# A change to a kernel

A Trainium2 kernel in raw Bass. Each change is traced through the code before it is run; then its result is given, and at the end why.

## The inputs

From the reference program:

~~~python
kernel_name = 'mk_perceiver_d1_seqx_r8_22f2fb'
~~~

The reference program's inputs, by name, type and shape:

~~~text
x: float32 [4, 128, 128]
ctx_1024: float32 [4, 2048, 128]
mask_Bx1xSxS2_if1: int32 [4, 1, 128, 2048]
L0_xattn_Wq: float32 [128, 128]
L0_xattn_bq: float32 [128]
L0_xattn_Wk: float32 [128, 128]
L0_xattn_bk: float32 [128]
L0_xattn_Wv: float32 [128, 128]
L0_xattn_bv: float32 [128]
L0_xattn_Wo: float32 [128, 128]
L0_xattn_bo: float32 [128]
L0_attn_wq: float32 [128, 128]
L0_attn_bq: float32 [128]
L0_attn_wk: float32 [128, 128]
L0_attn_bk: float32 [128]
L0_attn_wv: float32 [128, 128]
L0_attn_bv: float32 [128]
L0_ffn_W_exp: float32 [128, 512]
L0_ffn_b_exp: float32 [512]
L0_ffn_up_weights: float32 [9, 256, 2, 2]
L0_ffn_up_bias: float32 [512]
L0_ffn_down_weights: float32 [9, 256, 2, 2]
L0_ffn_W_con: float32 [512, 128]
L0_ffn_b_con: float32 [128]
L0_ffn_down_bias: float32 [128]
~~~

## The kernel

This version passes the check below. Parts that the changes do not touch are left out, as marked.

~~~python
from contextlib import ExitStack
import concourse.bass as bass
from concourse import mybir
F32 = mybir.dt.float32
BF16 = mybir.dt.bfloat16
I32 = mybir.dt.int32
ALU = mybir.AluOpType
ACT = mybir.ActivationFunctionType
AX = mybir.AxisListType
EPS = 1e-5
Q_PART = (0, 1, 2, 0, 1, 0)
K_PART = (0, 0, 0, 1, 1, 2)
SLOTS = len(Q_PART)
def perceiver_block(nc, x, ctx, mask, w_q, w_k, w_v, w_o, a_wqT, a_wkT, a_wvT, w_exp, b_exp, w_up,
                    up_bias, w_down, w_conT, bias_cols, bias_rows, out, q_scratch, q_full, row_scratch):
    B, S, D = x.shape
    KEYS = ctx.shape[1]
    H, DK = 16, 8
    KT = KEYS // 128
    PAIRS = H // 2
    G = B * PAIRS
    STEPS = KT // 2
    CHUNKS = KEYS // 512
    HID = w_exp.shape[1]
    HB = HID // 128
    STAGES = w_up.shape[0]
    ROWS = 16 * SLOTS
    MROWS = 3
    assert S == 128 and D == 128 and STEPS == 8 and CHUNKS == 4 and HB == 4
    with ExitStack() as es:
        def sb(name, shape, dt=F32):
            return es.enter_context(nc.sbuf_tensor(name, shape, dt))
        def psum(name, shape):
            return es.enter_context(nc.psum_tensor(name, shape, F32))
        def sem(name):
            return es.enter_context(nc.semaphore(name))
# ... lines 37 to 49 left out
        ident = sb("ident", [128, 128])
        identb = sb("identb", [128, 128], BF16)
        ones_rows = sb("ones_rows", [MROWS, KEYS // 2])
        cols = sb("cols", [128, 5])
        abq_s = sb("abq_s", [128, 1])
        rows = sb("rows", [128, 4, D])
        out_bias = sb("out_bias", [128, D])
        wq_sb, wk_sb, wv_sb, wo_sb = (sb(n, [128, D]) for n in ("wq_sb", "wk_sb", "wv_sb", "wo_sb"))
        aq_sb, ak_sb, av_sb = (sb(n, [128, D]) for n in ("aq_sb", "ak_sb", "av_sb"))
        ctx_sb = sb("ctx_sb", [128, KT, D])
        ctxT = sb("ctxT", [128, KEYS])
        kparts = sb("kparts", [128, 3, KEYS], BF16)
        krest = sb("krest", [128, 2, 512])
        kstack = sb("kstack", [128, 2, PAIRS, KEYS], BF16)
        qstack = sb("qstack", [128, B, PAIRS, 2 * S], BF16)
        vt = sb("vt", [128, 2, KT, H, DK + 1])
# ... lines 66 to 97 left out
        BLOCK = 32
        BLOCKS, INNER = HID // BLOCK, BLOCK.bit_length() - 1
# ... lines 100 to 118 left out
        ps_b = psum("ps_b", [128, 3, 512])
# ... lines 120 to 122 left out
        in_ctx = [sem(f"in_ctx{c}") for c in range(CHUNKS)]
# ... lines 124 to 131 left out
        dve = sem("dve_chain")
        pool = sem("pool_chain")
        act = sem("act_chain")
        consts = sem("consts")
        var_ready, rstd_ready, xn_ready, xnT_ps, xnT_ready, q_ps, qpair_ready = map(
            sem, ("var_ready", "rstd_ready", "xn_ready", "xnT_ps", "xnT_ready", "q_ps", "qpair_ready"))
        ctxT_ps, ctxT_ready, k_ps, k1_ready, k2_ready, k3_ready, v_ps, v_ready = map(
            sem, ("ctxT_ps", "ctxT_ready", "k_ps", "k1_ready", "k2_ready", "k3_ready", "v_ps", "v_ready"))
        a_ps, a_max, b_ps, p_ready, pv_done = map(sem, ("a_ps", "a_max", "b_ps", "p_ready", "pv_done"))
        negmax_ready, mparts_ready, m_ps, m_ready = map(sem, ("negmax_ready", "mparts_ready", "m_ps", "m_ready"))
        oT_ready, o_ps, osum_ready, att_ready, o_clear = map(sem, ("oT_ready", "o_ps", "osum_ready", "att_ready", "o_clear"))
        tail_ps, tail_sb, t_var, t_rs, t_xn_ready, s_max_ready, row_sums = map(
            sem, ("tail_ps", "tail_sb", "t_var", "t_rs", "t_xn_ready", "s_max_ready", "row_sums"))
        up_ready, up_b_ready, down_ready, up_ps, up_bps, up_bcol_ready, gelu_ready, dn_tps, w_dn_ready, dn_ps, y_ready = map(
# ... lines 146 to 154 left out
        def chain_of(eng, s):
            n = [0]
            def link(ins, wait=True):
                n[0] += 1
                ins.then_inc(s, 1)
                if wait:
                    eng.wait_ge(s, n[0])
            return link
        LAG = 2
        AHEAD = 2
        PREP = [(what, c) for c in range(CHUNKS) for what in ("turn", "k")] + [("v", c) for c in range(CHUNKS)]
        PREP_AT = {0: ("turn", 0), 2: ("turn", 1), 4: ("v", 0), 6: ("v", 1), 8: ("turn", 2), 14: ("turn", 3),
                   48: ("v", 2), 50: ("v", 3), 22: ("k", 0), 26: ("k", 1), 30: ("k", 2), 34: ("k", 3)}
        EARLY = {2: ("turn", 0), 3: ("turn", 1), 4: ("turn", 2), 5: ("turn", 3), 8: ("v", 0), 9: ("v", 1)}
        PREP_FIRST = {0: ("v", 2), 4: ("v", 3), 22: ("k", 0), 26: ("k", 1), 30: ("k", 2), 34: ("k", 3)}
        TAIL = ["turn_att", "project", "turn_x1", "qkv", "scores", "turn_p", "self_out", "turn_x2"]
        TAIL_AT = dict(zip((10, 12, 20, 38, 41, 44, 46, 54), TAIL))
        FFN_AT = {50: ("ffn", 0, "bias", 0), 52: ("ffn", 0, "down", 0)}
        def misc_task(g, k):
            b, p = divmod(g, PAIRS)
            at = STEPS * p + k
            prep_at = PREP_AT if b else PREP_FIRST
            if b + 1 < B and at in prep_at:
                return ("prep", b + 1) + prep_at[at]
            if b > 0 and at in TAIL_AT:
                return "tail", b - 1, TAIL_AT[at], 0
            if b == B - 1:
                return FFN_AT.get(at)
            return None
        SEARCH_AT = (48, 53, 57, 60)
        def ahead(g, k):
            if g == 0:
                return [(AHEAD - 1) * STEPS + 2 * k, (AHEAD - 1) * STEPS + 2 * k + 1]
            return [STEPS * (g + AHEAD) + k] if g + AHEAD < G else []
        def at(g, k, step):
            return STEPS * (g % PAIRS) + k == step
        def read_of(task):
            kind, b, what, c = task
            if kind == "ffn":
                return (up_bcol_ready if what == "bias" else w_dn_ready), 1
            if kind == "prep":
                if what == "k" and b >= B:
                    return g_k_ready, CHUNKS * (b - B) + c + 1
                return {"turn": ctxT_ready, "k": k2_ready, "v": v_ready}[what], CHUNKS * b + c + 1
            return tail_sb, len(TAIL) * b + TAIL.index(what) + 1
        MISC = (ps_m[:], ps_b[:, 2, :])
        bank, before = {}, {}
        last = [(v_ready, CHUNKS), (v_ready, CHUNKS)]
        for t_ in ([("prep", 1) + early_ for early_ in EARLY.values()]
                   + [misc_task(g_, k_) for g_ in range(G) for k_ in range(STEPS)]):
# ... lines 205 to 207 left out
                last[bank[t_]] = read_of(t_)
        second_free = last[1]
        for t_ in ([("tail", B - 1, what_, 0) for what_ in TAIL]
                   + [t_ for b_ in range(B, 2 * B) for t_ in [("prep", b_) + prep_ for prep_ in PREP]
                      + [("tail", b_, what_, 0) for what_ in TAIL]]):
            bank[t_] = 0
            before[t_] = last[0] if t_[:3] != ("prep", B, PREP[0][0]) or t_[3] != PREP[0][1] else (y_ready, B)
            last[0] = read_of(t_)
        PHASES = ((0, 1), (1, B))
        WARM, KEEP = 16, 8
        K_BANK = (ps_a[:, 0, :], ps_a[:, 1, :], ps_o[:, 1, :], ps_b[:, 1, :])
        V_BANK = (ps_m[:], ps_b[:, 0, :], ps_b[:, 2, :], ps_m[:])
        def k_loaded(b, p):
            if p < PAIRS - 2:
                return k_in[p], 16 * SLOTS * (b + 1)
            return (k_in[p], 16 * SLOTS * b) if b else (k_in_pool[p - PAIRS + 2], 16 * SLOTS)
        FFN_PHASES = ((0, B - 1), (B - 1, B))
        DOWN_BANK = (ps_o[:, 0, :], ps_o[:, 1, :], ps_a[:, 1, :], ps_m[:])
        def up_bank(j):
            return ps_b[:, j, :] if j < 3 else ps_a[:, 0, :]
        def g_bank(c):
            return ps_a[:, c, :] if c < 2 else ps_b[:, c - 2, :]
        def masked(eng):
            eng.wait_ge(flag_ready, 1)
            return eng.If(eng.value_load(flag[:], min_val=0, max_val=1) == 1)
        block = es.enter_context(nc.Block())
        @block.sync
        def _(sp):
            sp.dma_start(x_sb[:, 0, :], x[0]).then_inc(in_x, 16)
            sp.dma_start(ctx_sb[:, 0:4, :], ctx[0, 0:512, :].rearrange("(t k) d -> k t d", k=128)).then_inc(in_ctx[0], 16)
            sp.dma_start(wq_sb[:], w_q).then_inc(in_wq, 16)
            sp.dma_start(x_sb[:, 1:B, :], x[1:B].rearrange("b s d -> s b d")).then_inc(in_x1, 16)
            sp.dma_start(wk_sb[:], w_k).then_inc(in_wk, 16)
            sp.dma_start(cols[:], bias_cols).then_inc(in_wk, 16)
            for c in range(1, CHUNKS):
                sp.dma_start(ctx_sb[:, 4 * c:4 * c + 4, :],
                             ctx[0, 512 * c:512 * c + 512, :].rearrange("(t k) d -> k t d", k=128)).then_inc(in_ctx[c], 16)
            sp.dma_start(wv_sb[:], w_v).then_inc(in_wv, 16)
            sp.wait_ge(consts, 3)
            for buf in range(2):
                sp.dma_start(kstack[ROWS:ROWS + MROWS, buf, :, :].bitcast(F32),
                             ones_rows[:].unsqueeze(1).broadcast_to([MROWS, PAIRS, KEYS // 2])).then_inc(ones_in, 16)
            def load_q(b):
                for s in range(SLOTS):
                    sp.dma_start(qstack[16 * s:16 * s + 16, b, :, :],
                                 q_scratch[:, Q_PART[s], b, :].rearrange("(p r) c -> r p c", r=16)).then_inc(q_in[b], 16)
            def load_k(b, p, slots=range(SLOTS)):
                for s in slots:
                    sp.dma_start(kstack[16 * s:16 * s + 16, b % 2, p, :],
                                 kparts[16 * p:16 * p + 16, K_PART[s], :]).then_inc(k_in[p], 16)
            def load_ctx(b, c):
                sp.wait_ge(ctxT_ps, CHUNKS * (b - 1) + c + 1)
                sp.dma_start(ctx_sb[:, 4 * c:4 * c + 4, :],
                             ctx[b % B, 512 * c:512 * c + 512, :].rearrange("(t k) d -> k t d", k=128)).then_inc(in_ctx[c], 16)
            sp.wait_ge(qpair_ready, 2)
            sp.dma_start(q_scratch[:, :, 0, :], qpair[:, :, 0, :, :].rearrange("p i h s -> p i (h s)")).then_inc(q_out0, 16)
            sp.wait_ge(q_out0, 16)
            load_q(0)
            sp.wait_ge(k1_ready, CHUNKS)
            load_k(0, 0, range(0, 3))
            sp.wait_ge(k2_ready, CHUNKS)
            load_k(0, 0, range(3, 5))
            sp.wait_ge(k3_ready, CHUNKS)
            load_k(0, 0, range(5, 6))
            for c in range(CHUNKS):
# ... lines 273 to 282 left out
            for b in range(1, B):
                load_q(b)
            for dst, src in ((wo_sb, w_o), (aq_sb, a_wqT), (ak_sb, a_wkT), (av_sb, a_wvT)):
                sp.dma_start(dst[:], src).then_inc(in_tail, 16)
            for b in range(1, B):
                if b + 1 < B:
                    for c in range(CHUNKS):
                        load_ctx(b + 1, c)
                sp.wait_ge(k3_ready, CHUNKS * (b + 1))
                for p in range(PAIRS):
                    if b >= 2:
                        sp.wait_ge(b_ps, STEPS * ((b - 2) * PAIRS + p + 1))
                    load_k(b, p)
            for b in range(B):
                sp.wait_ge(b_ps, STEPS * (PAIRS * (B - 1) + b))
                sp.dma_start(mask_sb[:, b, :], mask[b, 0]).then_inc(mask_in, 16)
            def store(turn):
                for b in range(B):
                    sp.wait_ge(y_ready, B * turn + b + 1)
                    sp.dma_start(out[b], y_sb[:, b, :]).then_inc(y_out, 16)
                sp.wait_ge(y_out, 16 * B * (turn + 1))
            store(0)
            with masked(sp):
                sp.dma_start(g_q, q_full).then_inc(g_in_q, 16)
                for b in range(B):
                    for c in range(CHUNKS):
                        load_ctx(B + b, c)
                    if b >= 1:
                        sp.wait_ge(g_mask_read, b)
                    sp.dma_start(g_mask.bitcast(I32), mask[b, 0]).then_inc(g_in_mask, 16)
                store(1)
        @block.gpsimd
        def _(gp):
            link = chain_of(gp, pool)
            link(nc.gpsimd.memset(ident[:], 0.0))
            link(nc.gpsimd.affine_select(out=ident[:], in_=ident[:], compare_op=ALU.not_equal, fill=1.0, base=0,
                                         pattern=[[-1, 128]], channel_multiplier=1))
            nc.gpsimd.tensor_copy(identb[:], ident[:]).then_inc(consts, 1)
            nc.gpsimd.memset(neg_half[:], -0.5).then_inc(consts, 1)
            nc.gpsimd.memset(ones_rows[:], 1.0019378662109375).then_inc(consts, 1)
# ... lines 323 to 328 left out
            def split_third(b, c):
                n = CHUNKS * b + c
                gp.wait_ge(k2_ready, n + 1)
                sl = slice(512 * c, 512 * c + 512)
                nc.gpsimd.tensor_tensor(kparts[:, 2, sl], krest[:, c % 2, :], kparts[:, 1, sl],
                                        ALU.subtract).then_inc(k3_ready, 1)
            def split_max(g):
                i = g % 2
                gp.wait_ge(negmax_ready, g + 1)
                if g >= 2:
                    gp.wait_ge(m_ps, g - 1)
                link(nc.gpsimd.tensor_copy(mparts[:, i, :, 0], negmax[:, i, :]))
                link(nc.gpsimd.tensor_tensor(mrest[:, i, :], negmax[:, i, :], mparts[:, i, :, 0], ALU.subtract))
                link(nc.gpsimd.tensor_copy(mparts[:, i, :, 1], mrest[:, i, :]))
                nc.gpsimd.tensor_tensor(mparts[:, i, :, 2], mrest[:, i, :], mparts[:, i, :, 1],
                                        ALU.subtract).then_inc(mparts_ready, 1)
            def load_stage(n):
                src = w_up[n] if n < STAGES else w_down[2 * STAGES - 1 - n]
                gp.dma_start(stage_w[:, n % 2, :], src.partition_broadcast(128)).then_inc(in_stage[n % 2], 16)
# ... lines 348 to 387 left out
            PARTS = [("blocks", 0)] + [("up", n) for n in range(INNER)]
# ... lines 389 to 391 left out
            def power(i):
                gp.wait_ge(t_var, i + 1)
                nc.gpsimd.tensor_tensor(t_rstd[:], t_mom[:, 1:2], neg_half[:, 0:1], ALU.pow).then_inc(t_rs, 1)
            def load_k(p):
                for s in range(SLOTS):
                    gp.dma_start(kstack[16 * s:16 * s + 16, 0, p, :],
                                 kparts[16 * p:16 * p + 16, K_PART[s], :]).then_inc(k_in_pool[p - PAIRS + 2], 16)
# ... lines 399 to 405 left out
            for g in range(G):
# ... lines 407 to 409 left out
                if g == 0:
                    gp.dma_start(up_y[:, 0, :], w_exp).then_inc(in_ffn, 16)
                    gp.dma_start(down_y[:, STAGES % 2, :], w_conT).then_inc(in_ffn, 16)
                    gp.dma_start(block_y[:, 0, :], b_exp.rearrange("o (p c) -> (o p) c", p=BLOCKS)).then_inc(in_ffn, 16)
                    gp.dma_start(block_w[:], w_up[0:INNER, :].rearrange("s (p c) -> p s c", p=BLOCKS)).then_inc(in_ffn, 16)
                    gp.dma_start(ub_row[:], up_bias).then_inc(in_ffn, 16)
                    load_stage(0)
# ... lines 417 to 434 left out
        def _(act_e):
            link = chain_of(act_e, act)
            def take(task, src):
                kind, b, what, c = task
                n = CHUNKS * b + c
                sl = slice(512 * c, 512 * c + 512)
                if what == "turn":
                    act_e.wait_ge(ctxT_ps, n + 1)
                    nc.scalar.copy(ctxT[:, sl], src).then_inc(ctxT_ready, 1)
                elif what == "k" and b >= B:
                    act_e.wait_ge(k_ps, n + 1)
                    nc.scalar.activation(g_kT[:, sl], src, ACT.Identity, bias=cols[:, 1:2]).then_inc(g_k_ready, 1)
                elif what == "v" and b >= B:
                    act_e.wait_ge(v_ps, n + 1)
                    nc.scalar.copy(g_v[:, sl], src).then_inc(v_ready, 1)
                elif kind == "ffn":
                    return
                elif what == "k":
                    act_e.wait_ge(k_ps, n + 1)
                    if b == 0:
                        act_e.wait_ge(in_wk, 32)
                    elif c == 0:
                        for p in range(PAIRS):
                            act_e.wait_ge(*k_loaded(b - 1, p))
                    nc.scalar.activation(kparts[:, 0, sl], src, ACT.Identity, bias=cols[:, 1:2]).then_inc(k1_ready, 1)
                elif what == "v":
                    act_e.wait_ge(v_ps, n + 1)
                    if b >= 2:
                        act_e.wait_ge(pv_done, STEPS * PAIRS * (b - 1))
                    nc.scalar.copy(vt[:, b % 2, 4 * c:4 * c + 4, :, 0:DK],
                                   src.rearrange("p (t h d) -> p t h d", t=4, h=H)).then_inc(v_ready, 1)
                else:
                    if what in ("project", "self_out"):
                        return
                    act_e.wait_ge(tail_ps, len(TAIL) * b + TAIL.index(what) + 1)
                    if what == "turn_att":
                        nc.scalar.activation(attT[:], src[:, 0:S], ACT.Identity, bias=cols[:, 2:3]).then_inc(tail_sb, 1)
                    elif what == "turn_x1":
                        nc.scalar.copy(t_xnT[:], src[:, 0:S]).then_inc(tail_sb, 1)
                    elif what == "qkv":
                        link(nc.scalar.activation(s_qT[:], src[:, 0:S], ACT.Identity, bias=abq_s[:], scale=float(D) ** -0.5), wait=False)
                        link(nc.scalar.activation(s_kT[:], src[:, S:2 * S], ACT.Identity, bias=cols[:, 4:5]), wait=False)
                        nc.scalar.copy(s_v[:], src[:, 2 * S:2 * S + D]).then_inc(tail_sb, 1)
                    elif what == "scores":
                        act_e.wait_ge(s_max_ready, b + 1)
                        nc.scalar.activation(s_p[:], src[:, 0:S], ACT.Exp, bias=s_negmax[:],
                                             accum_out=s_sum[:]).then_inc(tail_sb, 1)
                    elif what == "turn_p":
                        nc.scalar.copy(s_pT[:], src[:, 0:S]).then_inc(tail_sb, 1)
                    elif what == "turn_x2":
                        nc.scalar.copy(f_xnT[:, S * (b % B):S * (b % B) + S], src[:, 0:S]).then_inc(tail_sb, 1)
            def exp_step(u):
                act_e.wait_ge(b_ps, u + 1)
                if u >= 4:
                    act_e.wait_ge(pv_done, u - 3)
                nc.scalar.activation(probs[:, u % 4, :], ps_b[:, u % 2, :], ACT.Exp).then_inc(p_ready, 1)
            def take_outputs(g):
                act_e.wait_ge(pv_done, STEPS * (g + 1))
                if g >= 2:
                    act_e.wait_ge(o_ps, g - 1)
                nc.scalar.copy(oT[:, g % 2, :], ps_o[:, g % 2, 0:S]).then_inc(oT_ready, 1)
            def place_max(g):
                act_e.wait_ge(m_ps, g + 1)
                nc.scalar.copy(qstack[ROWS:ROWS + MROWS, g // PAIRS, g % PAIRS, :],
                               ps_o[ROWS:ROWS + MROWS, g % 2, 256:384].bitcast(BF16)).then_inc(m_ready, 1)
            def take_xn(i):
                b0, b1 = PHASES[i]
                act_e.wait_ge(xnT_ps, i + 1)
                nc.scalar.copy(xnT[:, S * b0:S * b1], ps_m[:, S * b0:S * b1]).then_inc(xnT_ready, 1)
            take(("prep", 0, "turn", 0), ps_b[:, 0, :])
            take_xn(0)
            for c in range(CHUNKS):
                if c + 1 < CHUNKS:
                    take(("prep", 0, "turn", c + 1), ps_b[:, (c + 1) % 3, :])
                take(("prep", 0, "k", c), K_BANK[c])
                if c == 2:
                    take_xn(1)
            link(nc.scalar.mul(abq_s[:], cols[:, 3:4], float(D) ** -0.5))
            for c in range(CHUNKS):
                take(("prep", 0, "v", c), V_BANK[c])
# ... lines 515 to 528 left out
            def tail(b):
                for what in TAIL:
                    take(("tail", b, what, 0), ps_m[:])
            def hidden(turn, i):
                b0, b1 = FFN_PHASES[i]
                sl = slice(S * b0, S * b1)
                act_e.wait_ge(up_bcol_ready, 1)
                for j in range(HB):
                    act_e.wait_ge(up_ps, HB * (2 * turn + i) + j + 1)
                    nc.scalar.activation(f_h[:, j, sl], up_bank(j)[:, sl], ACT.Gelu,
                                         bias=up_bcol[:, j:j + 1]).then_inc(gelu_ready, 1)
            def last_tail(turn):
                for what in TAIL:
                    if what == "self_out":
                        hidden(turn, 0)
                    take(("tail", B * turn + B - 1, what, 0), ps_m[:])
                hidden(turn, 1)
# ... lines 546 to 563 left out
        def _(ve):
            link = chain_of(ve, dve)
            def norm_stats(src, st, mom, done):
                link(nc.vector.bn_stats(st, src))
                link(nc.vector.bn_aggr(mom, st))
                nc.vector.tensor_scalar_add(mom[:, 1:2], mom[:, 1:2], EPS).then_inc(done, 1)
            def split_k(b, c, src):
                n = CHUNKS * b + c
                sl = slice(512 * c, 512 * c + 512)
                ve.wait_ge(k1_ready, n + 1)
                if n >= 2:
                    ve.wait_ge(k3_ready, n - 1)
                link(nc.vector.scalar_tensor_tensor(out=krest[:, c % 2, :], in0=src, scalar=cols[:, 1:2],
                                                    in1=kparts[:, 0, sl], op0=ALU.add, op1=ALU.subtract))
                nc.vector.tensor_copy(kparts[:, 1, sl], krest[:, c % 2, :]).then_inc(k2_ready, 1)
            def chunk_max(ua):
                g, k = divmod(ua, STEPS)
                ve.wait_ge(a_ps, ua + 1)
                nc.vector.tensor_reduce(smax[:, g % 2, k // CHUNKS, k % CHUNKS:k % CHUNKS + 1], ps_a[:, ua % 2, :],
                                        AX.X, ALU.max).then_inc(a_max, 1)
            def row_max(g):
                ve.wait_ge(a_max, STEPS * (g + 1))
                if g >= 2:
                    ve.wait_ge(mparts_ready, g - 1)
                nc.vector.tensor_reduce(negmax[:, g % 2, :], smax[:, g % 2, :, :], AX.X, ALU.max,
                                        negate=True).then_inc(negmax_ready, 1)
            def sum_outputs(g):
                ve.wait_ge(o_ps, g + 1)
                src = ps_o[:, g % 2, 128:256].rearrange("q (e h r) -> q h r e", e=2, h=2)[:, :, 0:DK + 1, :]
                nc.vector.tensor_reduce(osum[:, (g // PAIRS) % 2, g % PAIRS, :, :], src, AX.X, ALU.add).then_inc(osum_ready, 1)
            def normalise(b):
                if b < B:
                    ve.wait_ge(osum_ready, PAIRS * (b + 1))
                if b >= 1:
                    ve.wait_ge(tail_ps, len(TAIL) * (b - 1) + 1)
                i = b % 2
                link(nc.vector.reciprocal(rsum[:, i, :, :], osum[:, i, :, :, DK]))
                nc.vector.tensor_tensor(att[:].rearrange("q (p h d) -> q p h d", p=PAIRS, h=2), osum[:, i, :, :, 0:DK],
                                        rsum[:, i, :, :].unsqueeze(3).broadcast_to([128, PAIRS, 2, DK]),
                                        ALU.mult).then_inc(att_ready, 1)
            def take(task, src):
                kind, b, what, c = task
                if what == "k" and b < B:
                    split_k(b, c, src)
                    return
                if kind == "ffn":
                    if what == "bias":
                        ve.wait_ge(up_bps, 1)
                        nc.vector.tensor_copy(up_bcol[:], src[:, 0:HB]).then_inc(up_bcol_ready, 1)
                    else:
                        ve.wait_ge(dn_tps, 1)
                        nc.vector.tensor_copy(xnT[:], src).then_inc(w_dn_ready, 1)
                    return
                if kind == "prep" or what not in ("project", "scores", "self_out"):
                    return
                if what == "self_out":
                    ve.wait_ge(tail_sb, len(TAIL) * b + TAIL.index("scores") + 1)
                    link(nc.vector.reciprocal(s_rsum[:], s_sum[:]))
                ve.wait_ge(tail_ps, len(TAIL) * b + TAIL.index(what) + 1)
                if what == "project":
                    nc.vector.tensor_tensor(x1[:], src[:, 0:D], xo_sb[:, b % B, :], ALU.add).then_inc(tail_sb, 1)
                    ve.wait_ge(tail_sb, len(TAIL) * b + TAIL.index(what) + 1)
                    norm_stats(x1[:], t_stats[:], t_mom[:], t_var)
                    link(nc.vector.tensor_tensor(x1v[:], x1[:], rows[:, 1, :], ALU.add), wait=False)
                elif what == "scores":
                    nc.vector.tensor_reduce(s_negmax[:], src[:, 0:S], AX.X, ALU.max, negate=True).then_inc(s_max_ready, 1)
                elif what == "self_out":
                    nc.vector.scalar_tensor_tensor(out=x2[:, b % B, :], in0=src[:, 0:D], scalar=s_rsum[:], in1=x1v[:],
                                                   op0=ALU.mult, op1=ALU.add).then_inc(tail_sb, 1)
                    ve.wait_ge(tail_sb, len(TAIL) * b + TAIL.index(what) + 1)
                    norm_stats(x2[:, b % B, :], t_stats[:], t_mom[:], t_var)
            def tail_norm(b, second):
                ve.wait_ge(t_rs, 2 * b + second + 1)
                nc.vector.tensor_scalar(t_xn[:], x2[:, b % B, :] if second else x1[:], t_mom[:, 0:1], t_rstd[:],
                                        ALU.subtract, ALU.mult).then_inc(t_xn_ready, 1)
            def search_mask(b):
                ve.wait_ge(mask_in, 16 * B)
                nc.vector.tensor_reduce(mask_min[:, b:b + 1], mask_sb[:, b, :], AX.X, ALU.min,
                                        apply_absolute_value=True).then_inc(mask_read, 1)
            def lowest_mask():
                ve.wait_ge(mask_read, B)
                nc.vector.tensor_reduce(mask_low[:], mask_min[:], AX.X, ALU.min).then_inc(low_ready, 1)
            def set_flag():
                ve.wait_ge(low_ps, 1)
                nc.vector.tensor_reduce(flag_f[:], ps_o[0:1, 0, 0:128], AX.X, ALU.min).then_inc(low_read, 1)
                ve.wait_ge(low_read, 1)
                nc.vector.tensor_scalar(flag[:], flag_f[:], 0.0, None, ALU.is_equal).then_inc(flag_ready, 1)
            def split_q(i):
                b0, b1 = PHASES[i]
                sl = slice(S * b0, S * b1)
                ve.wait_ge(q_ps, i + 1)
                link(nc.vector.tensor_scalar(qf[:, sl], ps_o[:, 0, sl], cols[:, 0:1], float(DK) ** -0.5, ALU.add, ALU.mult))
                link(nc.vector.tensor_copy(qparts[:, 0, sl], qf[:, sl]))
                link(nc.vector.tensor_tensor(qrest[:, sl], qf[:, sl], qparts[:, 0, sl], ALU.subtract))
                link(nc.vector.tensor_copy(qparts[:, 1, sl], qrest[:, sl]))
                link(nc.vector.tensor_tensor(qparts[:, 2, sl], qrest[:, sl], qparts[:, 1, sl], ALU.subtract))
                for j in range(2):
                    nc.vector.tensor_scalar(qpair[:, :, b0:b1, j, :], qparts[:, :, sl].rearrange("p i (b s) -> p i b s", s=S),
                                            parity[:, j:j + 1], None, ALU.mult).then_inc(qpair_ready, 1)
            def norm_x(i):
                b0, b1 = PHASES[i]
                ve.wait_ge(rstd_ready, i + 1)
                for b in range(b0, b1):
                    nc.vector.tensor_scalar(xn[:, b, :], x_sb[:, b, :], moments[:, b, 0:1], rstd[:, b:b + 1],
                                            ALU.subtract, ALU.mult).then_inc(xn_ready, 1)
            def stats_x(i):
                b0, b1 = PHASES[i]
                ve.wait_ge((in_x, in_x1)[i], 16)
                for b in range(b0, b1):
                    link(nc.vector.bn_stats(stats[:, b, :], x_sb[:, b, :]), wait=(b == b1 - 1))
                for b in range(b0, b1):
                    link(nc.vector.bn_aggr(moments[:, b, :], stats[:, b, :]), wait=(b == b1 - 1))
                nc.vector.tensor_scalar_add(moments[:, b0:b1, 1], moments[:, b0:b1, 1], EPS).then_inc(var_ready, 1)
# ... lines 677 to 720 left out
            def tail(b):
                for what in TAIL:
                    if what in ("turn_x1", "turn_x2"):
                        tail_norm(b, what == "turn_x2")
                    take(("tail", b, what, 0), ps_m[:])
                    if (b, what) == (B - 1, "project"):
                        lowest_mask()
                    if (b, what) == (B - 1, "qkv"):
                        set_flag()
            def result(turn):
                if turn == 0:
                    ve.wait_ge(down_ready, 1)
                link(nc.vector.tensor_tensor(x2b[:], x2[:], out_bias[:].unsqueeze(1).broadcast_to([128, B, D]), ALU.add))
                for b in range(B):
                    ve.wait_ge(dn_ps, B * turn + b + 1)
                    nc.vector.tensor_tensor(y_sb[:, b, :], DOWN_BANK[b][:, 0:D], x2b[:, b, :], ALU.add).then_inc(y_ready, 1)
            tail(B - 1)
            result(0)
            with masked(ve):
# ... lines 740 to 742 left out
                for b in range(B):
# ... lines 744 to 747 left out
                    LINKS = 2 * CHUNKS
# ... lines 749 to 770 left out
        def _(pe):
            def put(task, dst):
                kind, b, what, c = task
                n = CHUNKS * b + c
                if what == "bias":
                    pe.wait_ge(up_b_ready, 1)
                    for j in range(HB):
                        ins = nc.tensor.matmul(dst[:, j:j + 1], up_b[:, 128 * j:128 * j + 128], ident[0:1, 0:1],
                                               start=True, stop=True)
                    ins.then_inc(up_bps, 1)
                elif what == "down":
                    pe.wait_ge(down_ready, 1)
                    for j in range(HB):
                        ins = nc.tensor.transpose(dst[:, 128 * j:128 * j + 128], down_y[:, 0, 128 * j:128 * j + 128], ident[:])
                    ins.then_inc(dn_tps, 1)
                elif what == "turn":
                    pe.wait_ge(in_ctx[c], 16 * (b + 1))
                    for t in range(4):
                        ins = nc.tensor.transpose(dst[:, 128 * t:128 * t + 128], ctx_sb[:, 4 * c + t, :], ident[:])
                    ins.then_inc(ctxT_ps, 1)
                elif what == "k":
                    pe.wait_ge(ctxT_ready, n + 1)
                    pe.wait_ge(in_wk, 32)
                    nc.tensor.matmul(dst, wk_sb[:], ctxT[:, 512 * c:512 * c + 512], start=True, stop=True).then_inc(k_ps, 1)
                elif what == "v":
                    pe.wait_ge(ctxT_ready, n + 1)
                    pe.wait_ge(in_wv, 16)
                    for t in range(4):
                        key = 512 * c + 128 * t
                        ins = nc.tensor.matmul(dst[:, 128 * t:128 * t + 128], ctxT[:, key:key + 128], wv_sb[:],
                                               start=True, stop=True)
                    ins.then_inc(v_ps, 1)
                elif what == "turn_att":
                    pe.wait_ge(att_ready, b + 1)
                    nc.tensor.transpose(dst[:, 0:S], att[:], ident[:]).then_inc(tail_ps, 1)
                elif what == "project":
                    pe.wait_ge(in_tail, 64)
                    nc.tensor.matmul(dst[:, 0:D], attT[:], wo_sb[:], start=True, stop=True).then_inc(tail_ps, 1)
                elif what in ("turn_x1", "turn_x2"):
                    pe.wait_ge(t_xn_ready, 2 * b + 1 + (what == "turn_x2"))
                    nc.tensor.transpose(dst[:, 0:S], t_xn[:], ident[:]).then_inc(tail_ps, 1)
                elif what == "qkv":
                    nc.tensor.matmul(dst[:, 0:S], aq_sb[:], t_xnT[:], start=True, stop=True)
                    nc.tensor.matmul(dst[:, S:2 * S], ak_sb[:], t_xnT[:], start=True, stop=True)
                    nc.tensor.matmul(dst[:, 2 * S:2 * S + D], t_xnT[:], av_sb[:], start=True, stop=True).then_inc(tail_ps, 1)
                elif what == "scores":
                    nc.tensor.matmul(dst[:, 0:S], s_qT[:], s_kT[:], start=True, stop=True).then_inc(tail_ps, 1)
                elif what == "turn_p":
                    nc.tensor.transpose(dst[:, 0:S], s_p[:], ident[:]).then_inc(tail_ps, 1)
                elif what == "self_out":
                    nc.tensor.matmul(dst[:, 0:D], s_pT[:], s_v[:], start=True, stop=True).then_inc(tail_ps, 1)
            def put_misc(task):
                pe.wait_ge(*before[task])
                if task[0] == "tail" and task[2] != TAIL[0]:
                    pe.wait_ge(tail_sb, len(TAIL) * task[1] + TAIL.index(task[2]))
                put(task, MISC[bank[task]])
            def scores_by_query(ua):
                g, k = divmod(ua, STEPS)
                b, p = divmod(g, PAIRS)
                if k == 0:
                    pe.wait_ge(*k_loaded(b, p))
                    pe.wait_ge(q_in[b], 16 * SLOTS)
                if ua >= 2:
                    pe.wait_ge(a_max, ua - 1)
                h, c = divmod(k, CHUNKS)
                nc.tensor.matmul(ps_a[:, ua % 2, :], qstack[0:ROWS, b, p, S * h:S * h + S],
                                 kstack[0:ROWS, b % 2, p, 512 * c:512 * c + 512], start=True, stop=True).then_inc(a_ps, 1)
# ... lines 838 to 871 left out
            def turn_outputs(g):
                pe.wait_ge(oT_ready, g + 1)
                if g + 2 < G:
                    pe.wait_ge(m_ready, g + 3)
                nc.tensor.transpose(ps_o[:, g % 2, 128:256], oT[:, g % 2, :], ident[:]).then_inc(o_ps, 1)
            def turn_max(g):
                pe.wait_ge(mparts_ready, g + 1)
                if g >= 2:
                    pe.wait_ge(oT_ready, g - 1)
                for h in range(2):
                    ins = nc.tensor.transpose(ps_o[ROWS:ROWS + MROWS, g % 2, 256 + 64 * h:320 + 64 * h].bitcast(BF16),
                                              mparts[:, g % 2, h, :], identb[:])
                ins.then_inc(m_ps, 1)
            def turn_xn(i):
                for b in range(*PHASES[i]):
                    pe.wait_ge(xn_ready, b + 1)
                    ins = nc.tensor.transpose(ps_m[:, S * b:S * b + S], xn[:, b, :], ident[:])
                ins.then_inc(xnT_ps, 1)
            def project_q(i):
                sl = slice(S * PHASES[i][0], S * PHASES[i][1])
                pe.wait_ge(xnT_ready, i + 1)
                nc.tensor.matmul(ps_o[:, 0, sl], wq_sb[:], xnT[:, sl], start=True, stop=True).then_inc(q_ps, 1)
            def keep_clock(n, dst=ps_b[:, 0, 0:64]):
                for i in range(n):
                    nc.tensor.transpose(dst.bitcast(BF16), identb[:], identb[:])
            pe.wait_ge(consts, 1)
            keep_clock(WARM)
            put(("prep", 0, "turn", 0), ps_b[:, 0, :])
            turn_xn(0)
            keep_clock(KEEP, ps_a[:, 1, 0:64])
            pe.wait_ge(in_wq, 16)
            project_q(0)
            put(("prep", 0, "k", 0), K_BANK[0])
            put(("prep", 0, "turn", 1), ps_b[:, 1, :])
            put(("prep", 0, "turn", 2), ps_b[:, 2, :])
            put(("prep", 0, "k", 1), K_BANK[1])
            pe.wait_ge(ctxT_ready, 1)
            put(("prep", 0, "turn", 3), ps_b[:, 0, :])
            put(("prep", 0, "k", 2), K_BANK[2])
            turn_xn(1)
            put(("prep", 0, "k", 3), K_BANK[3])
            project_q(1)
            for c in range(CHUNKS):
                if c == 1:
                    pe.wait_ge(ctxT_ready, CHUNKS)
                if c == 3:
                    pe.wait_ge(v_ready, 1)
                put(("prep", 0, "v", c), V_BANK[c])
            pe.wait_ge(k2_ready, CHUNKS)
            pe.wait_ge(v_ready, CHUNKS)
            keep_clock(2 * WARM)
            for ua in range((AHEAD - 1) * STEPS):
# ... lines 924 to 952 left out
            def tail(b):
                for what in TAIL:
                    put_misc(("tail", b, what, 0))
            def up(turn, i, j):
                b0, b1 = FFN_PHASES[i]
                pe.wait_ge(tail_sb, len(TAIL) * (B * turn + b1))
                if (turn, i) == (0, 0):
                    pe.wait_ge(*((p_ready, STEPS * G), (p_ready, STEPS * G), second_free, (a_max, STEPS * G))[j])
                nc.tensor.matmul(up_bank(j)[:, S * b0:S * b1], up_y[:, STAGES % 2, 128 * j:128 * j + 128],
                                 f_xnT[:, S * b0:S * b1], start=True, stop=True).then_inc(up_ps, 1)
            def down(turn, b):
                i = int(b == B - 1)
                pe.wait_ge(w_dn_ready, 1)
                pe.wait_ge(gelu_ready, HB * (2 * turn + i + 1))
                if (turn, b) == (0, 0):
                    pe.wait_ge(low_read, 1)
                for j in range(HB):
                    ins = nc.tensor.matmul(DOWN_BANK[b][:, 0:D], f_h[:, j, S * b:S * b + S], w_dn[:, j, :],
                                           start=(j == 0), stop=(j == HB - 1))
                ins.then_inc(dn_ps, 1)
# ... lines 973 to 988 left out
            with masked(pe):
                for b in range(B):
# ... lines 991 to 994 left out
                    with pe.Fori(0, H) as h:
                        n = h + H * b + 1
                        pe.wait_ge(g_qh_ready, n)
                        for c in range(CHUNKS):
                            ins = nc.tensor.matmul(g_bank(c), g_qh, g_kT[:, 512 * c:512 * c + 512], start=True, stop=True)
                        ins.then_inc(g_s_ps, 1)
                        pe.wait_ge(g_p_ready, n)
                        for t in range(KT):
                            ins = nc.tensor.transpose(g_bank(t // 4)[:, 128 * (t % 4):128 * (t % 4) + 128],
                                                      g_s[:, 128 * t:128 * t + 128], ident[:])
                        ins.then_inc(g_pT_ps, 1)
                        pe.wait_ge(g_pT_ready, n)
                        for t in range(KT):
                            ins = nc.tensor.matmul(ps_m[:, 0:DK], g_pT[:, 128 * t:128 * t + 128],
                                                   g_v[:, bass.ds(h * DK + D * t, DK)], start=(t == 0), stop=(t == KT - 1))
                        ins.then_inc(g_o_ps, 1)
                    pe.wait_ge(g_o_read, 2 * H * (b + 1))
                    if b < B - 1:
                        tail(B + b)
                last_tail(1)
def kernel(**inputs):
    import numpy as np
    import concourse.bacc as bacc
    from concourse.bass_utils import run_bass_kernel_spmd
    def arr(name):
        return np.asarray(inputs[name])
    def flat(a):
        return a.reshape(1, -1)
    arrays = {
        "x": arr("x"),
        "ctx": arr("ctx_1024"),
        "mask": arr("mask_Bx1xSxS2_if1"),
        "w_q": arr("L0_xattn_Wq"), "w_k": arr("L0_xattn_Wk"), "w_v": arr("L0_xattn_Wv"), "w_o": arr("L0_xattn_Wo"),
        "a_wqT": arr("L0_attn_wq").T, "a_wkT": arr("L0_attn_wk").T, "a_wvT": arr("L0_attn_wv").T,
        "w_exp": arr("L0_ffn_W_exp"), "b_exp": flat(arr("L0_ffn_b_exp")),
        "w_up": arr("L0_ffn_up_weights").reshape(len(arr("L0_ffn_up_weights")), -1),
        "up_bias": flat(arr("L0_ffn_up_bias")),
# ... lines 1032 to 1038 left out
    aps = [nc.dram_tensor(f"in_{n}", a.shape, mybir.dt.from_np(a.dtype), kind="ExternalInput").ap() for n, a in arrays.items()]
    shape = arrays["x"].shape
    out = nc.dram_tensor("out_x", shape, F32, kind="ExternalOutput").ap()
    q_scratch = nc.dram_tensor("q_scratch", (128, 3, shape[0], 2 * shape[1]), BF16).ap()
    q_full = nc.dram_tensor("q_full", (128, shape[0] * shape[1]), F32).ap()
    row_scratch = nc.dram_tensor("row_scratch", arrays["b_exp"].shape, F32).ap()
# ... lines 1045 to 1048 left out
~~~

## The check

Each version is built for the chip and then run in the instruction-level simulator with its race detector on. The run must end, and the outputs must be finite and agree with the reference within bounds. A version can fail by a data race, a semaphore race, a deadlock, NaN or inf, wrong values, a read of memory that it has not written, or a refusal by the build. The simulator fills memory that was never written with NaN and refuses most reads of bytes that still belong to an earlier tile.

## Change 1, to the kernel above

~~~diff
--- before.py
+++ after.py
@@ -11,10 +11,10 @@
 Q_PART = (0, 1, 2, 0, 1, 0)
 K_PART = (0, 0, 0, 1, 1, 2)
 SLOTS = len(Q_PART)
-def perceiver_block(nc, x, ctx, mask, w_q, w_k, w_v, w_o, a_wqT, a_wkT, a_wvT, w_exp, b_exp, w_up,
+def perceiver_block(nc, x, ctxT_in, mask, w_q, w_k, w_v, w_o, a_wqT, a_wkT, a_wvT, w_exp, b_exp, w_up,
                     up_bias, w_down, w_conT, bias_cols, bias_rows, out, q_scratch, q_full, row_scratch):
     B, S, D = x.shape
-    KEYS = ctx.shape[1]
+    KEYS = ctxT_in.shape[2]
     H, DK = 16, 8
     KT = KEYS // 128
     PAIRS = H // 2
@@ -56,7 +56,6 @@
         out_bias = sb("out_bias", [128, D])
         wq_sb, wk_sb, wv_sb, wo_sb = (sb(n, [128, D]) for n in ("wq_sb", "wk_sb", "wv_sb", "wo_sb"))
         aq_sb, ak_sb, av_sb = (sb(n, [128, D]) for n in ("aq_sb", "ak_sb", "av_sb"))
-        ctx_sb = sb("ctx_sb", [128, KT, D])
         ctxT = sb("ctxT", [128, KEYS])
         kparts = sb("kparts", [128, 3, KEYS], BF16)
         krest = sb("krest", [128, 2, 512])
@@ -135,8 +134,8 @@
         consts = sem("consts")
         var_ready, rstd_ready, xn_ready, xnT_ps, xnT_ready, q_ps, qpair_ready = map(
             sem, ("var_ready", "rstd_ready", "xn_ready", "xnT_ps", "xnT_ready", "q_ps", "qpair_ready"))
-        ctxT_ps, ctxT_ready, k_ps, k1_ready, k2_ready, k3_ready, v_ps, v_ready = map(
-            sem, ("ctxT_ps", "ctxT_ready", "k_ps", "k1_ready", "k2_ready", "k3_ready", "v_ps", "v_ready"))
+        k_ps, k1_ready, k2_ready, k3_ready, v_ps, v_ready = map(
+            sem, ("k_ps", "k1_ready", "k2_ready", "k3_ready", "v_ps", "v_ready"))
         a_ps, a_max, b_ps, p_ready, pv_done = map(sem, ("a_ps", "a_max", "b_ps", "p_ready", "pv_done"))
         negmax_ready, mparts_ready, m_ps, m_ready = map(sem, ("negmax_ready", "mparts_ready", "m_ps", "m_ready"))
         oT_ready, o_ps, osum_ready, att_ready, o_clear = map(sem, ("oT_ready", "o_ps", "osum_ready", "att_ready", "o_clear"))
@@ -162,10 +161,10 @@
             return link
         LAG = 2
         AHEAD = 2
-        PREP = [(what, c) for c in range(CHUNKS) for what in ("turn", "k")] + [("v", c) for c in range(CHUNKS)]
-        PREP_AT = {0: ("turn", 0), 2: ("turn", 1), 4: ("v", 0), 6: ("v", 1), 8: ("turn", 2), 14: ("turn", 3),
+        PREP = [("k", c) for c in range(CHUNKS)] + [("v", c) for c in range(CHUNKS)]
+        PREP_AT = {4: ("v", 0), 6: ("v", 1),
                    48: ("v", 2), 50: ("v", 3), 22: ("k", 0), 26: ("k", 1), 30: ("k", 2), 34: ("k", 3)}
-        EARLY = {2: ("turn", 0), 3: ("turn", 1), 4: ("turn", 2), 5: ("turn", 3), 8: ("v", 0), 9: ("v", 1)}
+        EARLY = {8: ("v", 0), 9: ("v", 1)}
         PREP_FIRST = {0: ("v", 2), 4: ("v", 3), 22: ("k", 0), 26: ("k", 1), 30: ("k", 2), 34: ("k", 3)}
         TAIL = ["turn_att", "project", "turn_x1", "qkv", "scores", "turn_p", "self_out", "turn_x2"]
         TAIL_AT = dict(zip((10, 12, 20, 38, 41, 44, 46, 54), TAIL))
@@ -195,7 +194,7 @@
             if kind == "prep":
                 if what == "k" and b >= B:
                     return g_k_ready, CHUNKS * (b - B) + c + 1
-                return {"turn": ctxT_ready, "k": k2_ready, "v": v_ready}[what], CHUNKS * b + c + 1
+                return {"k": k2_ready, "v": v_ready}[what], CHUNKS * b + c + 1
             return tail_sb, len(TAIL) * b + TAIL.index(what) + 1
         MISC = (ps_m[:], ps_b[:, 2, :])
         bank, before = {}, {}
@@ -211,7 +210,7 @@
                    + [t_ for b_ in range(B, 2 * B) for t_ in [("prep", b_) + prep_ for prep_ in PREP]
                       + [("tail", b_, what_, 0) for what_ in TAIL]]):
             bank[t_] = 0
-            before[t_] = last[0] if t_[:3] != ("prep", B, PREP[0][0]) or t_[3] != PREP[0][1] else (y_ready, B)
+            before[t_] = last[0] if t_ != ("prep", B) + PREP[0] else (y_ready, B)
             last[0] = read_of(t_)
         PHASES = ((0, 1), (1, B))
         WARM, KEEP = 16, 8
@@ -234,14 +233,13 @@
         @block.sync
         def _(sp):
             sp.dma_start(x_sb[:, 0, :], x[0]).then_inc(in_x, 16)
-            sp.dma_start(ctx_sb[:, 0:4, :], ctx[0, 0:512, :].rearrange("(t k) d -> k t d", k=128)).then_inc(in_ctx[0], 16)
+            sp.dma_start(ctxT[:, 0:512], ctxT_in[0, :, 0:512]).then_inc(in_ctx[0], 16)
             sp.dma_start(wq_sb[:], w_q).then_inc(in_wq, 16)
             sp.dma_start(x_sb[:, 1:B, :], x[1:B].rearrange("b s d -> s b d")).then_inc(in_x1, 16)
             sp.dma_start(wk_sb[:], w_k).then_inc(in_wk, 16)
             sp.dma_start(cols[:], bias_cols).then_inc(in_wk, 16)
             for c in range(1, CHUNKS):
-                sp.dma_start(ctx_sb[:, 4 * c:4 * c + 4, :],
-                             ctx[0, 512 * c:512 * c + 512, :].rearrange("(t k) d -> k t d", k=128)).then_inc(in_ctx[c], 16)
+                sp.dma_start(ctxT[:, 512 * c:512 * c + 512], ctxT_in[0, :, 512 * c:512 * c + 512]).then_inc(in_ctx[c], 16)
             sp.dma_start(wv_sb[:], w_v).then_inc(in_wv, 16)
             sp.wait_ge(consts, 3)
             for buf in range(2):
@@ -256,9 +254,9 @@
                     sp.dma_start(kstack[16 * s:16 * s + 16, b % 2, p, :],
                                  kparts[16 * p:16 * p + 16, K_PART[s], :]).then_inc(k_in[p], 16)
             def load_ctx(b, c):
-                sp.wait_ge(ctxT_ps, CHUNKS * (b - 1) + c + 1)
-                sp.dma_start(ctx_sb[:, 4 * c:4 * c + 4, :],
-                             ctx[b % B, 512 * c:512 * c + 512, :].rearrange("(t k) d -> k t d", k=128)).then_inc(in_ctx[c], 16)
+                sp.wait_ge(k_ps, CHUNKS * (b - 1) + c + 1)
+                sp.wait_ge(v_ps, CHUNKS * (b - 1) + c + 1)
+                sp.dma_start(ctxT[:, 512 * c:512 * c + 512], ctxT_in[b % B, :, 512 * c:512 * c + 512]).then_inc(in_ctx[c], 16)
             sp.wait_ge(qpair_ready, 2)
             sp.dma_start(q_scratch[:, :, 0, :], qpair[:, :, 0, :, :].rearrange("p i h s -> p i (h s)")).then_inc(q_out0, 16)
             sp.wait_ge(q_out0, 16)
@@ -438,10 +436,7 @@
                 kind, b, what, c = task
                 n = CHUNKS * b + c
                 sl = slice(512 * c, 512 * c + 512)
-                if what == "turn":
-                    act_e.wait_ge(ctxT_ps, n + 1)
-                    nc.scalar.copy(ctxT[:, sl], src).then_inc(ctxT_ready, 1)
-                elif what == "k" and b >= B:
+                if what == "k" and b >= B:
                     act_e.wait_ge(k_ps, n + 1)
                     nc.scalar.activation(g_kT[:, sl], src, ACT.Identity, bias=cols[:, 1:2]).then_inc(g_k_ready, 1)
                 elif what == "v" and b >= B:
@@ -501,11 +496,8 @@
                 b0, b1 = PHASES[i]
                 act_e.wait_ge(xnT_ps, i + 1)
                 nc.scalar.copy(xnT[:, S * b0:S * b1], ps_m[:, S * b0:S * b1]).then_inc(xnT_ready, 1)
-            take(("prep", 0, "turn", 0), ps_b[:, 0, :])
             take_xn(0)
             for c in range(CHUNKS):
-                if c + 1 < CHUNKS:
-                    take(("prep", 0, "turn", c + 1), ps_b[:, (c + 1) % 3, :])
                 take(("prep", 0, "k", c), K_BANK[c])
                 if c == 2:
                     take_xn(1)
@@ -783,17 +775,12 @@
                     for j in range(HB):
                         ins = nc.tensor.transpose(dst[:, 128 * j:128 * j + 128], down_y[:, 0, 128 * j:128 * j + 128], ident[:])
                     ins.then_inc(dn_tps, 1)
-                elif what == "turn":
+                elif what == "k":
                     pe.wait_ge(in_ctx[c], 16 * (b + 1))
-                    for t in range(4):
-                        ins = nc.tensor.transpose(dst[:, 128 * t:128 * t + 128], ctx_sb[:, 4 * c + t, :], ident[:])
-                    ins.then_inc(ctxT_ps, 1)
-                elif what == "k":
-                    pe.wait_ge(ctxT_ready, n + 1)
                     pe.wait_ge(in_wk, 32)
                     nc.tensor.matmul(dst, wk_sb[:], ctxT[:, 512 * c:512 * c + 512], start=True, stop=True).then_inc(k_ps, 1)
                 elif what == "v":
-                    pe.wait_ge(ctxT_ready, n + 1)
+                    pe.wait_ge(in_ctx[c], 16 * (b + 1))
                     pe.wait_ge(in_wv, 16)
                     for t in range(4):
                         key = 512 * c + 128 * t
@@ -896,24 +883,17 @@
                     nc.tensor.transpose(dst.bitcast(BF16), identb[:], identb[:])
             pe.wait_ge(consts, 1)
             keep_clock(WARM)
-            put(("prep", 0, "turn", 0), ps_b[:, 0, :])
             turn_xn(0)
             keep_clock(KEEP, ps_a[:, 1, 0:64])
             pe.wait_ge(in_wq, 16)
             project_q(0)
             put(("prep", 0, "k", 0), K_BANK[0])
-            put(("prep", 0, "turn", 1), ps_b[:, 1, :])
-            put(("prep", 0, "turn", 2), ps_b[:, 2, :])
             put(("prep", 0, "k", 1), K_BANK[1])
-            pe.wait_ge(ctxT_ready, 1)
-            put(("prep", 0, "turn", 3), ps_b[:, 0, :])
             put(("prep", 0, "k", 2), K_BANK[2])
             turn_xn(1)
             put(("prep", 0, "k", 3), K_BANK[3])
             project_q(1)
             for c in range(CHUNKS):
-                if c == 1:
-                    pe.wait_ge(ctxT_ready, CHUNKS)
                 if c == 3:
                     pe.wait_ge(v_ready, 1)
                 put(("prep", 0, "v", c), V_BANK[c])
@@ -1022,7 +1002,7 @@
         return a.reshape(1, -1)
     arrays = {
         "x": arr("x"),
-        "ctx": arr("ctx_1024"),
+        "ctxT": arr("ctx_1024").transpose(0, 2, 1),
         "mask": arr("mask_Bx1xSxS2_if1"),
         "w_q": arr("L0_xattn_Wq"), "w_k": arr("L0_xattn_Wk"), "w_v": arr("L0_xattn_Wv"), "w_o": arr("L0_xattn_Wo"),
         "a_wqT": arr("L0_attn_wq").T, "a_wkT": arr("L0_attn_wk").T, "a_wvT": arr("L0_attn_wv").T,
~~~

### Trace

1. The diff, in order:
 - Argument `ctx` becomes `ctxT_in`, with KEYS from `shape[2]`.
 - `ctx_sb` goes; `ctxT` [128, KEYS] is now filled by DMA.
 - Semaphores `ctxT_ps` and `ctxT_ready` go.
 - `PREP`, `PREP_AT` and `EARLY` lose their "turn" entries; `read_of` and the `before` test are adapted.
 - The SP chunk loads write `ctxT[:, 512c:512c+512]`, with `in_ctx[c]` += 16.
 - `load_ctx` waits on `k_ps` and `v_ps` instead of `ctxT_ps`.
 - ACT loses the turn copies.
 - PE "k" and "v" wait on `in_ctx[c]`; the prologue loses four turns and two `ctxT_ready` waits.
 - The host passes `ctx_1024` transposed (0, 2, 1).

2. Shapes. The host array is [B, 128, 2048], so `ctxT_in.shape[2]` = 2048 and KT = 16, STEPS = 8, CHUNKS = 4, as the assert asks. `ctxT_in[0, :, 0:512]` is [128, 512] fp32 with a contiguous last dim, matching its destination. Partition = feature d and free = key, which is what the transposes of `ctx_sb` produced. `a_wqT` is already passed as a transposed view in the same way. Values agree, and the matmul reads legal SBUF.

3. First writer of `ctxT`. Chunk c of batch 0 comes from the SP DMA with `in_ctx[c]` reaching 16; k(0,c) and v(0,c) both wait `in_ctx[c]` >= 16. For batch b the wait is 16(b+1). Only one DMA per chunk is in flight, because the next load waits for readers that themselves waited for the previous full count. That is the full-count rule the Trainium skill states for DMA semaphores ("Why a DMA increments its semaphore by 16 and not by 1").

4. Does the reload overwrite `ctxT` while it is read? `load_ctx(b, c)` waits `k_ps` >= 4(b-1)+c+1 and `v_ps` >= 4(b-1)+c+1. Both tasks of a batch are issued in chunk order, v with its increment on the fourth matmul. Both readers of chunk c in batch b-1 are therefore complete. No race here.

5. Prologue banks after the removals. Gone: turns into `ps_b` 0, 1, 2, 0 and the waits `ctxT_ready` 1 and 4. Remaining:
 - k0 into `ps_a` 0, k1 into `ps_a` 1, k2 into `ps_o` 1, k3 into `ps_b` 1.
 - v0 into `ps_m`, v1 into `ps_b` 0, v2 into `ps_b` 2, v3 into `ps_m`.
 The removed `ctxT_ready` waits guarded ACT reads of `ps_b` 0 that no longer exist. `turn_xn(1)` writes `ps_m` after `project_q(0)` waited `xnT_ready` 1, so ACT's read of that bank is over. v0 overwrites `ps_m` after `project_q(1)` waited `xnT_ready` 2. v3 follows `v_ready` 1. `project_q(1)` writes `ps_o` 0, where `split_q(0)` reads; the vector order there is left out.

6. Can the first reload stall? The call for batch 1 presumably lies in the left-out SP lines. Whatever its place, `load_ctx(1, c)` would need `k_ps` and `v_ps` c+1, met by prologue tasks that need no SP work beyond the initial loads. No cycle is visible.

7. Size of B, needed for the later reloads. `nc.vector.tensor_copy(xnT[:], src)` takes a 512-wide `src`, and `xnT` is indexed as `S * b0:S * b1` with `PHASES` ending at B. With S = 128 that gives B = 4. `DOWN_BANK` has four entries indexed by b, which agrees.

8. SP loop, b = 1. `load_ctx(2, c)` waits `k_ps` and `v_ps` >= 4+c+1, that is 5 to 8. Tasks of batch 1: v0, v1 in `EARLY`; v2 at 0, v3 at 4; k at 22, 26, 30, 34 of batch 0. SP gets through after step 34. Then `k3_ready` >= 8 and `load_k(1, p)` follow. The first need for batch 1's keys is ua = 64, given by `ahead(6, 0)` = [8·8+0], step 48 of batch 0. Steps 34 < 48: this trip runs.

9. SP loop, b = 2. `b + 1 < B` is 3 < 4, so `load_ctx(3, c)` is called before `load_k(2, p)`. For c = 2 it needs `v_ps` >= 11, for c = 3 `v_ps` >= 12. Who raises these? v(2,2) and v(2,3), scheduled by `PREP_AT` (b = 1): v0 at 4, v1 at 6, k at 22 to 34, `48: ("v", 2), 50: ("v", 3)`. Step 50 is g = 14, k = 2. Before the change the wait was on turn(2,3), at step 14.

10. What does PE need by step 50? `ahead(14, 0)` returns [8·(14+2)+0] = [128]. `scores_by_query(128)`: g = 16, k = 0, b = 2, p = 0. It runs `pe.wait_ge(*k_loaded(b, p))`, and `k_loaded(2, 0)` is (`k_in[0]`, 16·6·3 = 288). Increments on `k_in[0]`: `load_k(0, 0)` gives 96, `load_k(1, 0)` 192, `load_k(2, 0)` 288. The last is issued by SP only after `load_ctx(3, 3)`.

11. Is the circle closed on every order? PE at (g = 14, k = 0) waits for `k_in[0]` = 288. SP waits for `v_ps` 12 in `load_ctx(3, 3)`, and that comes from PE at (14, 2), later in PE's own stream. If v(2,2) precedes the scores within step 48, `v_ps` stops at 11; otherwise at 10. Either is short of 12. Could another path load those keys? Pool's `load_k` increments only `k_in_pool` and writes slot 0 for p = 6, 7; `k_loaded(2, 0)` names `k_in[0]`. The PE main loop is left out, but `ahead` and `misc_task` fix the step numbers, and a gap of two steps does not depend on order inside a step.

12. Remaining places. In the masked branch `load_ctx(B + b, c)` waits on k and v of the previous batch; `PREP` issues all k then all v, so chunk counts are monotone and no key stack stands behind them. `before` for ("prep", B, "k", 0) is still (`y_ready`, B), since `t_ != ("prep", B) + PREP[0]` compares the same tuple. Butterfly and outputs are not touched.

13. Weighing. Data layout, reload ordering and banks hold where printed. The reload of `ctxT` for batch 3 now stands in SP's in-order stream before batch 2's key stack, and waits for v(2,3) at step 50, while PE needs that stack at step 48. This stop is met on every schedule, so the forecast is a hang in batch 1.

Verdict before the run: it deadlocks (chance of passing: 4 in 100).

### Result

The version deadlocked.

~~~text
DeadlockException: Deadlock detected!
simulate(): machine quiescent with 6 timeline(s) still parked — deadlock:
  Core 0: PE waits for SP, SP waits for PE.
  The program has branches, so an instruction said to be still to come may never run.
  Core 0: PE is stuck at I-5265 (EventSemaphore, just before kernel.py:823): k_in0 (Sem122) is 192 and must be >= 288. SP I-227 (DMACopy, kernel.py:254) would add 16, but comes 4 instructions after I-221, where SP is stuck; 11 more instructions would add to it.
  Core 0: SP is stuck at I-221 (DMACopy, kernel.py:259): v_ps (Sem149) is 10 and must be >= 11. PE I-5278 (Matmult, kernel.py:787) would add 1, but comes 10 instructions after I-5265, where PE is stuck; 21 more instructions would add to it.
  Core 0: PL is stuck at I-716 (EventSemaphore, just before kernel.py:338): negmax_ready (Sem156) is 15 and must be >= 16. DVE I-2811 (TensorReduce, kernel.py:580) would add 1, but comes 2 instructions after I-2808, where DVE is stuck; 16 more instructions would add to it.
  Core 0: DVE is stuck at I-2808 (TensorReduce, kernel.py:574): a_ps (Sem151) is 128 and must be >= 129. PE I-5266 (Matmult, kernel.py:823) would add 1, but comes 1 instruction after I-5265, where PE is stuck; 127 more instructions would add to it.
  Core 0: ACT is stuck at I-1503 (EventSemaphore, just before kernel.py:485): b_ps (Sem153) is 113 and must be >= 114. PE I-5281 (Matmult, kernel.py:836) would add 1, but comes 12 instructions after I-5265, where PE is stuck; 142 more instructions would add to it.
~~~

## Trying a fix

Steps 9 to 11 found it: PE parks with `k_in0` at 192 of 288, while SP parks in `load_ctx(3, 2)` with `v_ps` at 10 of 11. One repair is to issue `load_k(2, p)` ahead of that wait; reordering SP's loop does so and keeps the guard on `ctxT`.

~~~diff
--- before.py
+++ after.py
@@ -284,7 +284,4 @@
                 sp.dma_start(dst[:], src).then_inc(in_tail, 16)
             for b in range(1, B):
-                if b + 1 < B:
-                    for c in range(CHUNKS):
-                        load_ctx(b + 1, c)
                 sp.wait_ge(k3_ready, CHUNKS * (b + 1))
                 for p in range(PAIRS):
@@ -292,4 +289,7 @@
                         sp.wait_ge(b_ps, STEPS * ((b - 2) * PAIRS + p + 1))
                     load_k(b, p)
+                if b + 1 < B:
+                    for c in range(CHUNKS):
+                        load_ctx(b + 1, c)
             for b in range(B):
                 sp.wait_ge(b_ps, STEPS * (PAIRS * (B - 1) + b))
~~~

`load_k(2, p)` now needs `k3_ready` 12, raised after step 34 of batch 1, and `b_ps` up to 64, from batch 0, so step 48 is served. `load_ctx(3, 3)` then gets `v_ps` 12 at step 50, before v(3,0) at step 4 of batch 2. For batch 3, `b_ps` 128 and `k3_ready` 16 also precede the need. The remaining risk is a race or a bank order in left-out lines that the deadlock hid; a pass is likely. Chance of passing: 86 in 100.

The patched version passed the check.

The run confirms that `load_k(2, p)` ahead of `load_ctx(3, c)` breaks the circle and that no race or bank fault stood behind it; the patched version was not run on a chip. The patch cures the fault but adds some order that is not needed: all four reloads now stand behind the wait on `k3_ready`, though chunks 0 and 1 of batch 3 could be issued once the k and v tasks of batch 2 on those chunks are done.

## Why change 1 failed

The deciding rule comes from the code and the message: two in-order streams each wait for an increment that stands later in the other. The passing kernel was protected because `load_ctx` waited there for `ctxT_ps`, raised by turns at steps 0 to 14. A chip would hang too (not run); the Trainium skill's page on debugging hangs names unsatisfiable semaphore waits as a cause.

The trace in hindsight. Steps 9 to 11 decided it, with the right cause. Step 11 is false where it says "SP waits for `v_ps` 12 in `load_ctx(3, 3)`": SP stopped one call earlier, in `load_ctx(3, 2)`. The result settles the order that step 11 left open: the scores come before v(2,2) within step 48. Step 12 is false where it says that `before` for ("prep", B, "k", 0) is "still" (`y_ready`, B): before the change that entry belonged to ("prep", B, "turn", 0), and it passed to the k task as the new first task, which does no harm. The result also supports B = 4 in step 7: `a_ps` at 128, plus 1, plus 127 more is 256 = `STEPS * G`. Step 6 rested on left-out SP lines, and step 11 on a left-out PE loop, whose order it handled both ways. Step 5 left the vector order open; the patched version passed with those lines unchanged.

To carry over. When a reload's buffer changes from one freed early to one freed by later readers, find the scheduled step of the new last reader and compare it with the step at which the other engine needs whatever the in-order DMA queue issues behind that reload. Do this for each batch, since the first trips may use another schedule.
